# A change to a kernel

A Trainium2 kernel in raw Bass. Each change is traced through the code before it is run; then its result is given, and at the end why.

## The inputs

From the reference program:

~~~python
kernel_name = 'mk_flamingo_gated_d2_seqx_r4_70f2af'
~~~

The reference program's inputs, by name, type and shape:

~~~text
x: float32 [4, 512, 256]
ctx_1024: float32 [4, 64, 256]
mask_1x1xSxS2_ik0: int32 [1, 1, 512, 64]
g_xattn: float32 [2]
g_ffn: float32 [2]
L0_xattn_Wq: float32 [256, 256]
L0_xattn_Wk: float32 [256, 256]
L0_xattn_Wv: float32 [256, 256]
L0_xattn_Wo: float32 [256, 256]
L0_ffn_Wr: float32 [256, 8]
L0_ffn_br: float32 [8]
L0_ffn_W1: float32 [8, 256, 1024]
L0_ffn_b1: float32 [8, 1024]
L0_ffn_W2: float32 [8, 1024, 512]
L0_ffn_b2: float32 [8, 512]
L0_ffn_W3: float32 [8, 512, 256]
L0_ffn_b3: float32 [8, 256]
L1_xattn_Wq_w: float32 [256, 256]
L1_xattn_Wq_b: float32 [256]
L1_xattn_Wk_w: float32 [256, 256]
L1_xattn_Wk_b: float32 [256]
L1_xattn_Wv_w: float32 [256, 256]
L1_xattn_Wv_b: float32 [256]
L1_xattn_Wo_w: float32 [256, 256]
L1_xattn_Wo_b: float32 [256]
L1_ffn_gate_w: float32 [2, 256]
L1_ffn_w1: float32 [2, 256, 1024]
L1_ffn_b1: float32 [2, 1024]
L1_ffn_w2: float32 [2, 1024, 256]
L1_ffn_b2: float32 [2, 256]
L1_ffn_sw1: float32 [256, 1024]
L1_ffn_sb1: float32 [1024]
L1_ffn_sw2: float32 [1024, 256]
L1_ffn_sb2: float32 [256]
~~~

## The kernel

This version passes the check below. Parts that the changes do not touch are left out, as marked.

~~~python
import numpy as np
from contextlib import ExitStack
import concourse.bass as bass
from concourse import mybir
F32 = mybir.dt.float32
F32R = mybir.dt.float32r
BF16 = mybir.dt.bfloat16
I32 = mybir.dt.int32
ALU = mybir.AluOpType
ACT = mybir.ActivationFunctionType
AX = mybir.AxisListType
B, S, D = 4, 512, 256
KEYS = 64
HEADS = 16
HD = D // HEADS
P = 128
T = B * S
NT = T // P
TB = S // P
C = D // P
PAIRS = HEADS // 2
HPC = HEADS // C
E0, F1, F2 = 8, 1024, 512
E1, FH = 2, 1024
# ... lines 25 to 37 left out
def f32(ap):
    return ap.bitcast(F32)
# ... lines 40 to 86 left out
def sigmoid_attention(nc, k, io):
    QUADS = PAIRS // C
# ... lines 89 to 93 left out
    ctx = ExitStack()
    with ctx:
        def sb(name, shape, dt=F32):
            return ctx.enter_context(nc.sbuf_tensor(f"a_{name}", shape, dt))
        def sem(name):
            k["spent"].append(nc.alloc_semaphore(name=f"a_{name}"))
            return k["spent"][-1]
        w_raw, ctx_raw = k["w_raw"], k["ctx_raw"]
        w_hi, w_lo = sb("w_hi", [P, 4, C, D], F32R), sb("w_lo", [P, 4, C, D], F32R)
        kT = sb("kT", [P, C, B, KEYS])
        kz_hi, kz_lo = (sb(n, [P, C, B, PAIRS // C, 2, KEYS], F32R) for n in ("kz_hi", "kz_lo"))
        odd = sb("odd", [P, 2])
        vz = sb("vz", [P, B, PAIRS, 2 * HD])
# ... lines 107 to 125 left out
        c_ld, ctxh_ok, ctxl_ok = sem("c_ld"), sem("ctxh_ok"), sem("ctxl_ok")
        wh_ok, wl_ok, kp_done, kT_ok, odd_ok, kzh_ok, kzl_ok = (
            sem(n) for n in ("wh_ok", "wl_ok", "kp_done", "kT_ok", "odd_ok", "kzh_ok", "kzl_ok"))
        vp_done, vz_ok, vz0, kz0 = sem("vp_done"), sem("vz_ok"), sem("vz0"), sem("kz0")
# ... lines 130 to 142 left out
        ps = k["ps"]
        block = ctx.enter_context(nc.Block(no_gpsimd_drain=True))
# ... lines 145 to 171 left out
        def _(pool):
# ... lines 173 to 185 left out
            flat = f32(kz_lo[:].rearrange("p c b r a n -> p (c b r a n)"))
# ... lines 187 to 233 left out
        def _(act):
# ... lines 235 to 255 left out
            flat = kz_hi[:].rearrange("p c b r a n -> p (c b r a n)").rearrange("p (a n) -> p a n", n=P)
# ... lines 257 to 262 left out
            def normalised(q, b, out, done):
                for i in range(HALF):
                    last = nc.scalar.activation(out[:, i, :], k["x"][:, b * TB + i, :], ACT.Identity,
                                                bias=ln_shift[:, q, i:i + 1], scale=ln_rstd[:, q, i:i + 1])
# ... lines 267 to 318 left out
        def _(dve):
# ... lines 320 to 338 left out
            def norm_1(b):
                dve.wait_ge(x_ld[b], 16)
                statistics(b, 0)
# ... lines 342 to 383 left out
            def weights_lo(n, w):
                dve.wait_ge(wh_ok, n + 1)
                nc.vector.tensor_tensor(w_lo[:, w], w_raw[:, w], f32(w_hi[:, w]), ALU.subtract).then_inc(wl_ok, 1)
            dve.wait_ge(mk_ok, 2)
            nc.vector.tensor_reduce(odd[:], k["head_rows"][:].rearrange("p (j a) -> p a j", a=2), AX.X, ALU.add).then_inc(odd_ok, 1)
            norm_1(0)
            dve.wait_ge(odd_ok, 1)
            dve.wait_ge(ctxh_ok, 1)
            nc.vector.tensor_tensor(ctx_lo[:].rearrange("p c b t n -> p (c b) t n"),
                                    ctx_raw[:].rearrange("p c b n -> p (c b) n")[:, :, None, :].to_broadcast([P, C * B, 2, KEYS]),
                                    f32(ctx_hi[:].rearrange("p c b t n -> p (c b) t n")), ALU.subtract).then_inc(ctxl_ok, 1)
# ... lines 395 to 397 left out
            def spread_lo(j):
                for a in range(2):
                    dve.wait_ge(kzh_ok, 2 * j + a + 1)
                    r = slice(2 * HD * j, 2 * HD * (j + 1))
                    hi, lo = (t[r, :, :, j, a, :].rearrange("p c b n -> p (c b) n") for t in (kz_hi, kz_lo))
                    nc.vector.scalar_tensor_tensor(out=lo, in0=kT[r].rearrange("p c b n -> p (c b) n"), scalar=odd[r, a:a + 1], in1=f32(hi),
                                                   op0=ALU.mult, op1=ALU.subtract).then_inc(kzl_ok, 1)
# ... lines 405 to 415 left out
            for b in range(B):
                dve.wait_ge(vp_done, C * (b % C + 1))
                src = ps[:, 6 + b % C, b // C * D:(b // C + 1) * D].rearrange("p (j a d) -> p j a d", a=2, d=HD)
# ... lines 419 to 421 left out
                last.then_inc(vz_ok, 1)
# ... lines 423 to 446 left out
        def _(pe):
# ... lines 448 to 503 left out
            def scores(b, pairs):
                for j in pairs:
# ... lines 506 to 509 left out
                    if n < QUADS:
                        pe.wait_ge(kzl_ok, 2 * r + 2)
                    hi, lo = (t[:, c, b, r].rearrange("p a n -> p (a n)") for t in (kz_hi, kz_lo))
                    mm3(nc, ps[:, 4 + n % 2, :], hi, lo, qT_hi[:, b % 2, c], qT_lo[:, b % 2, c], True, True).then_inc(s_done, 1)
            def weighted(b, c):
                pe.wait_ge(p_ok, b * PAIRS + (c + 1) * QUADS)
                if b == 0:
                    pe.wait_ge(vz_ok, B)
# ... lines 518 to 533 left out
            pe.wait_ge(ctxl_ok, 1)
# ... lines 535 to 539 left out
            last.then_inc(kp_done, 1)
            q_proj(0)
            pe.wait_ge(wl_ok, 3)
            for b in (0, 2, 1, 3):
# ... lines 544 to 546 left out
                last.then_inc(vp_done, 1)
            pe.wait_ge(kT_ok, 1)
            pe.wait_ge(ql_ok, 1)
            for s in range(B + 1):
# ... lines 551 to 564 left out
                if s < B:
                    weighted(s, 0)
                    scores(s, range(5, PAIRS))
# ... lines 568 to 580 left out
def softmax_attention(nc, k, io):
    NORMS = [(0, 0), (1, 0), (2, 0), (3, 0), (0, 1), (1, 1), (2, 1), (3, 1)]
    NTH = {n: i for i, n in enumerate(NORMS)}
    TICKS = NT + 2 * TB + 3
# ... lines 585 to 590 stand in the diff
            return ctx.enter_context(nc.sbuf_tensor(f"s_{name}", shape, dt))
        def sem(name):
            return ctx.enter_context(nc.semaphore(f"s_{name}"))
        kz_hi, kz_lo, vz, w_raw = k["kz_hi"], k["kz_lo"], k["vz"], k["w_raw"]
# ... lines 595 to 602 left out
        bq, bo = sb("bq", [P, C]), sb("bo", [P, D])
        bo_hi, bo_lo, ones_r = sb("bo_hi", [P, D], F32R), sb("bo_lo", [P, D], F32R), sb("ones_r", [P, P], F32R)
        rw, rw_hi, rw_lo = sb("rw", [P, C, E1]), sb("rw_hi", [P, C, E1], F32R), sb("rw_lo", [P, C, E1], F32R)
        mask_i, cap = sb("mask_i", [P, TB, KEYS], I32), sb("cap", [P, TB, KEYS])
        sc = sb("sc", [P, 3, HEADS, KEYS])
        top = sb("top", [P, 2, HEADS])
        pT = sb("pT", [P, PAIRS, S])
# ... lines 610 to 612 left out
        c_ld, cst_ok, cap_ok, bo0 = sem("c_ld"), sem("cst_ok"), sem("cap_ok"), sem("bo0")
        wh_ok, wl_ok = sem("wh_ok"), sem("wl_ok")
        yg_ok = [sem(f"yg_ok{b}") for b in range(B)]
        xa_ok = sem("xa_ok")
# ... lines 617 to 623 left out
        y_done, y_used, lg_done, lg_ok = (sem(n) for n in ("y_done", "y_used", "lg_done", "lg_ok"))
        fb_ld, f1_ld, f2_ld = sem("fb_ld"), [sem(f"f1_ld{h}") for h in range(2)], [sem(f"f2_ld{h}") for h in range(2)]
        f1h_ok, f1l_ok, f2h_ok, f2l_ok = (sem(n) for n in ("f1h_ok", "f1l_ok", "f2h_ok", "f2l_ok"))
        u_hb, u_relu, u_hh, u_hl, u_y, u_used = (sem(n) for n in ("u_hb", "u_relu", "u_hh", "u_hl", "u_y", "u_used"))
        WQ, WO = range(2)
        ps = k["ps"]
# ... lines 630 to 662 stand in the diff
        @block.gpsimd
        def _(pool):
            def gather(b):
# ... lines 666 to 676 stand in the diff
                    nc.gpsimd.tensor_tensor(sc[:, n % 3], sc[:, n % 3], top[:, n % 2, :, None].to_broadcast([P, HEADS, KEYS]),
                                            ALU.subtract).then_inc(sub_ok, 1)
                if 1 <= n < NT + 1:
# ... lines 680 to 685 stand in the diff
                q = NTH[b, kind]
                act.wait_ge(rs_ok, q + 1)
                for i in range(TB):
                    last = nc.scalar.activation(out[:, i, :], k["x"][:, b * TB + i, :], ACT.Identity,
                                                bias=ln_shift[:, q, i:i + 1], scale=ln_rstd[:, q, i:i + 1])
                last.then_inc(done, 1)
            def norm_1(b):
                if b:
                    act.wait_ge(t1_done, b)
                norm(b, 0, xq, n1_ok)
            def transposed_hi(b, done, ok):
                act.wait_ge(done, b + 1)
                nc.scalar.activation(k["xT_hi"][:, :, b * S:(b + 1) * S], ps[:, 0:2, :], ACT.Copy).then_inc(ok, 1)
            def q_hi(b):
# ... lines 700 to 702 left out
                for m in range(C):
                    last = nc.scalar.activation(qT_hi[:, b % 2, m], ps[:, 2 + m, :], ACT.Identity, bias=bq[:, m:m + 1])
                last.then_inc(qh_ok, 1)
            def hidden(u):
                for m in range(MH):
# ... lines 708 to 711 left out
                    nc.scalar.activation(u32[:, m % TB, :], ps[:, 6 + m % 2, 0:SLOT], ACT.Relu,
                                         bias=k["fb1"][:, E1 * MH + m:E1 * MH + m + 1]).then_inc(u_relu, 1)
            nc.scalar.activation(ctx_hi, k["ctx_raw"][:, :, :, None, :].to_broadcast([P, C, B, 2, KEYS]), ACT.Copy).then_inc(ctxh_ok, 1)
            act.wait_ge(k["wa_ld"], 32)
            for w in range(2):
                nc.scalar.activation(kw_hi[:, w], w_raw[:, w], ACT.Copy).then_inc(kwh_ok, 1)
            for w in range(2):
                nc.scalar.activation(w_hi[:, w], w_raw[:, 2 + w], ACT.Copy).then_inc(wh_ok, 1)
# ... lines 720 to 738 stand in the diff
            norm_1(1)
            transposed_hi(1, t1_done, th1_ok)
            for n in range(TICKS):
# ... lines 742 to 744 left out
                if r == 3 and 0 <= b - 1 < B:
# ... lines 746 to 748 left out
                    nc.scalar.activation(oT_hi[:], ps[:, 2:4, :], ACT.Copy).then_inc(oh_ok, 1)
                if 1 <= n < NT + 1:
                    act.wait_ge(sub_ok, n)
                    nc.scalar.activation(sc[:, (n - 1) % 3], sc[:, (n - 1) % 3], ACT.Exp, scale=SCALE).then_inc(p_ok, 1)
                if 2 <= n < NT + 2:
# ... lines 754 to 757 left out
                    nc.scalar.activation(pT[:, :, i * P:(i + 1) * P], ps[:, 4:6, :].rearrange("p a (j q) -> p (a j) q", q=P),
                                         ACT.Copy).then_inc(pc_ok, 1)
                if r == 0 and 0 <= b - 3 < B:
# ... lines 761 to 766 stand in the diff
                    transposed_hi(b + 2, t1_done, th1_ok)
                if n == NT:
                    act.wait_ge(s_done, NT)
                    for h in range(2):
                        act.wait_ge(f2_ld[h], 16)
                        nc.scalar.activation(sw2_hi(h), f32(sw2_lo(h)), ACT.Copy).then_inc(f2h_ok, 1)
                if n in FIRST:
                    hidden(FIRST[n])
        @block.vector
        def _(dve):
# ... lines 777 to 793 left out
            def norm_1(b):
                dve.wait_ge(yg_ok[b], 16 * TB)
# ... lines 796 to 801 stand in the diff
                dve.wait_ge(th, b + 1)
                nc.vector.tensor_tensor(k["xT_lo"][:, :, b * S:(b + 1) * S], ps[:, 0:2, :],
                                        f32(k["xT_hi"][:, :, b * S:(b + 1) * S]), ALU.subtract).then_inc(tl, 1)
            def q_lo(b):
                dve.wait_ge(qh_ok, b + 1)
                for m in range(C):
                    last = nc.vector.scalar_tensor_tensor(out=qT_lo[:, b % 2, m], in0=ps[:, 2 + m, :], scalar=bq[:, m:m + 1],
                                                          in1=f32(qT_hi[:, b % 2, m]), op0=ALU.add, op1=ALU.subtract)
                last.then_inc(ql_ok, 1)
            def bounded(n):
# ... lines 812 to 814 left out
                nc.vector.scalar_tensor_tensor(out=sc[:, n % 3], in0=ps[:, 6:8, :].rearrange("p c (h n) -> p (c h) n", h=HPC), scalar=MASKED,
                                               in1=cap[:, n % TB, None, :].to_broadcast([P, HEADS, KEYS]),
# ... lines 817 to 820 left out
                nc.vector.tensor_reduce(top[:, n % 2], sc[:, n % 3], AX.X, ALU.max).then_inc(mx_ok, 1)
            def reciprocals(n):
# ... lines 823 to 825 left out
                nc.vector.tensor_reduce(den[:, n % 2], sc[:, n % 3], AX.X, ALU.add).then_inc(den_ok, 1)
# ... lines 827 to 834 left out
            def logits(b):
                dve.wait_ge(lg_done, b + 1)
                nc.vector.tensor_copy(k["lg1"][:, b * TB:(b + 1) * TB, :],
                                      ps[:, 0, 0:TB * E1].rearrange("p (i e) -> p i e", e=E1)).then_inc(lg_ok, 1)
            def hidden(u):
                if u:
                    dve.wait_ge(u_y, HALVES * u)
                for m in range(MH):
# ... lines 843 to 846 left out
                    nc.vector.tensor_tensor(uh_lo[:, m], u32[:, m % TB, :], f32(uh_hi[:, m]), ALU.subtract).then_inc(u_hl, 1)
            def add_shared(u):
                for t in range(HALVES):
                    dve.wait_ge(u_y, HALVES * u + t + 1)
                    x_tile = k["x"][:, u * HALVES + t, :]
                    nc.vector.scalar_tensor_tensor(out=x_tile, in0=ps[:, 4 + t, 0:D], scalar=k["tg"][:, 3:4], in1=x_tile,
                                                   op0=ALU.mult, op1=ALU.add).then_inc(u_used, 1)
            nc.vector.tensor_reduce(odd[:], k["head_rows"][:].rearrange("p (j a) -> p a j", a=2), AX.X, ALU.add).then_inc(odd_ok, 1)
            dve.wait_ge(ctxh_ok, 1)
            nc.vector.tensor_tensor(ctx_lo.rearrange("p c b t n -> p (c b) t n"),
                                    k["ctx_raw"][:].rearrange("p c b n -> p (c b) n")[:, :, None, :].to_broadcast([P, C * B, 2, KEYS]),
                                    f32(ctx_hi.rearrange("p c b t n -> p (c b) t n")), ALU.subtract).then_inc(ctxl_ok, 1)
            for w in range(2):
                dve.wait_ge(kwh_ok, w + 1)
                nc.vector.tensor_tensor(kw_lo[:, w], w_raw[:, w], f32(kw_hi[:, w]), ALU.subtract).then_inc(kwl_ok, 1)
            for w in range(2):
# ... lines 863 to 875 stand in the diff
            nc.vector.memset(cap[:, 0, :], 1.0).then_inc(cst_ok, 1)
            dve.wait_ge(cst_ok, 3)
            nc.vector.tensor_tensor(rw_lo[:], rw[:], f32(rw_hi[:]), ALU.subtract).then_inc(cst_ok, 1)
            nc.vector.tensor_tensor(bo_lo[:], bo[:], f32(bo_hi[:]), ALU.subtract).then_inc(cst_ok, 1)
            nc.vector.tensor_copy(ones_r[:].rearrange("p (a n) -> p a n", a=2), cap[:, 0:1, :].to_broadcast([P, 2, KEYS])).then_inc(cst_ok, 1)
            dve.wait_ge(cst_ok, 6)
            nc.vector.tensor_scalar(cap[:], mask_i[:], 0.0, HUGE - MASKED, ALU.not_equal, ALU.mult).then_inc(cap_ok, 1)
# ... lines 883 to 903 stand in the diff
                if n < NT:
                    bounded(n)
# ... lines 906 to 909 left out
                if r == 0:
                    if 0 <= b - 3 < B:
                        transposed_lo(b - 3, th2_ok, tl2_ok)
                    if b + 2 < B:
                        norm_1(b + 2)
# ... lines 915 to 922 left out
                if r == 3:
                    if b + 2 < B:
                        transposed_lo(b + 2, th1_ok, tl1_ok)
# ... lines 926 to 935 stand in the diff
                    add_shared(SECOND[n - 1])
        @block.tensor
        def _(pe):
# ... lines 939 to 946 left out
            def q_proj(b):
# ... lines 948 to 953 left out
                for m in range(C):
                    for c in range(C):
                        w = slice(m * P, (m + 1) * P)
# ... lines 957 to 970 left out
            def probs_T(n):
                if n == 0:
                    pe.wait_ge(vz_ok, B)
# ... lines 974 to 1011 left out
            def first_layer(u):
                pe.wait_ge(tl2_ok, u * SLOT // S + 1)
                pe.wait_ge(f1l_ok, 2)
# ... lines 1015 to 1026 left out
            def second_layer(u):
                pe.wait_ge(f2l_ok, 2)
                for t in range(HALVES):
# ... lines 1030 to 1033 left out
                    r = slice(t * P, (t + 1) * P)
                    for j in range(MH):
                        if t == 0:
                            pe.wait_ge(u_hl, u * MH + j + 1)
                        d = slice(j % 4 * D, (j % 4 + 1) * D)
                        last = mm3(nc, ps[:, 4 + t, 0:D], uh_hi[:, j, r], uh_lo[:, j, r],
                                   sw2_hi(j // 4)[:, d], sw2_lo(j // 4)[:, d], j == 0, j == MH - 1)
                    last.then_inc(u_y, 1)
            pe.wait_ge(ctxl_ok, 1)
            pe.wait_ge(kwl_ok, 1)
            for m in range(C):
                for c in range(C):
                    w = slice(m * P, (m + 1) * P)
                    last = mm3(nc, ps[:, 2 + m, 0:B * KEYS], kw_hi[:, 0, c, w], kw_lo[:, 0, c, w],
                               ctx_hi[:, c, :, 0, :], ctx_lo[:, c, :, 0, :], c == 0, c == C - 1)
            last.then_inc(kp_done, 1)
            pe.wait_ge(kwl_ok, 2)
            for b in range(B):
                for c in range(C):
                    last = mm3(nc, value_rows(b), ctx_hi[:, c, b].rearrange("p t n -> p (t n)"),
                               ctx_lo[:, c, b].rearrange("p t n -> p (t n)"), kw_hi[:, 1, c, :], kw_lo[:, 1, c, :], c == 0, c == C - 1)
                last.then_inc(vp_done, 1)
            input_T(0)
            pe.wait_ge(kT_ok, 1)
            q_proj(0)
            pe.wait_ge(cst_ok, 6)
            pe.wait_ge(kzl_ok, 2 * QUADS)
            scores(0)
            input_T(1)
            for n in range(TICKS):
                b, r = divmod(n, TB)
                if r == 2 and 0 <= b - 1 < B:
                    weighted(b - 1)
# ... lines 1067 to 1101 left out
def routing_steps(nc, k, L, sb, sem):
# ... lines 1103 to 1121 left out
    seen = sb("seen", [P, E + 1])
# ... lines 1123 to 1126 left out
        sem(n) for n in ("r_chain", "consts", "oh_ok", "pre_ok", "pos_ok", "scat", "meta_ok"))
    if L:
        exp_step = sem("exp_step")
    ps = k["ps"]
# ... lines 1131 to 1152 left out
    def on_dve(dve, between=lambda step: None):
# ... lines 1154 to 1165 left out
        if L:
            link(nc.vector.tensor_reduce(top[:], lg[:], AX.X, ALU.max))
            nc.vector.tensor_tensor(eq[:], lg[:], top[:, :, None].to_broadcast([P, NT, E]), ALU.subtract).then_inc(exp_step, 1)
# ... lines 1169 to 1211 left out
def experts_phase(nc, k, io):
    BL = M1 + M2
    ctx = ExitStack()
    with ctx:
        def sb(name, shape, dt=F32):
            return ctx.enter_context(nc.sbuf_tensor(f"e_{name}", shape, dt))
        def sem(name):
            return ctx.enter_context(nc.semaphore(f"e_{name}"))
# ... lines 1220 to 1239 left out
        b_ld, w1_ld, w3_ld, xg_ld, y_st = (sem(n) for n in ("b_ld", "w1_ld", "w3_ld", "xg_ld", "y_st"))
        w1h_ok, w1l_ok, w2h_ok, w2l_ok, w3h_ok, w3l_ok = (sem(n) for n in ("w1h_ok", "w1l_ok", "w2h_ok", "w2l_ok", "w3h_ok", "w3l_ok"))
        gt_done, gh_ok, gl_ok, hb_done = (sem(n) for n in ("gt_done", "gh_ok", "gl_ok", "hb_done"))
        gelu_ok, hh_ok, hl_ok, y_done, y_used = (sem(n) for n in ("gelu_ok", "hh_ok", "hl_ok", "y_done", "y_used"))
        ps, meta, xs, ys = k["ps"], k["meta0"], k["xs0"], k["ys0"]
        kz_hi, kz_lo, vz = k["kz_hi"], k["kz_lo"], k["vz"]
        LAST, UNITS = B - 1, T // SLOT
        r_top, r_posf = sb("r_top", [P, TB]), sb("r_posf", [P, TB])
        r_eq, r_place = sb("r_eq", [P, TB, E0]), sb("r_place", [P, TB, E0])
        r_oh = sb("r_oh", [P, TB, E0], BF16)
        step, over = sb("r_step", [P, UNITS]), sb("r_over", [P, E0, UNITS])
        slots, some, ends, seen, ones, word = (sb(n, [P, w]) for n, w in (
            ("r_slots", E0), ("r_some", E0), ("r_ends", E0 + 1), ("r_prior", E0 + 1), ("r_ones", E0), ("r_word", E0)))
# ... lines 1253 to 1255 left out
        bounds, posy = sb("r_bounds", [P, E0]), sb("r_posy", [P, NT])
        after, gone = sb("r_after", [P, NT, E0]), sb("r_gone", [P, NT])
# ... lines 1258 to 1264 stand in the diff
            sp.wait_ge(meta_ok, 2)
            with sp.Fori(0, E0) as e:
                n0, n1, v = slots_of(nc, sp, meta, e, SLOTS0)
                with sp.If(n0 < n1):
# ... lines 1269 to 1271 left out
                    for h in range(2):
                        sp.wait_ge(w2l_ok, v * M2 + (h + 1) * M2 // 2)
                        cols = slice(h * M2 // 2, (h + 1) * M2 // 2)
# ... lines 1275 to 1278 left out
            for which in range(2):
                for f in range(E1 + 1):
                    sp.dma_start(k["fw"][which, f], io["fw"][which, f]).then_inc(fw_st, 16)
            sp.wait_ge(fw_st, 16 * 2 * (E1 + 1))
        @block.gpsimd
        def _(pool):
            def bucket_of(s):
                block = pool.value_load(rows[0:1, bass.ds(s, 1)], min_val=0, max_val=E0 * UNITS)
                return xs[bass.ds(block * SLOT, SLOT), :].rearrange("(t p) d -> p t d", p=P)
# ... lines 1288 to 1332 left out
        @block.scalar
        def _(act):
            def slot(s, v=None):
                for m in range(BL):
                    act.wait_ge(hb_done, s * BL + m + 2)
                    act.wait_ge(hl_ok, s * BL + m + 1)
                    nc.scalar.activation(h32[:, m % RING], ps[:, HIDDEN_BANKS[m % RING], 0:SLOT], ACT.Gelu,
                                         bias=be[:, m:m + 1]).then_inc(gelu_ok, 1)
                    if v is not None and m in W2_AT:
                        i = W2_AT.index(m)
                        if i % 2 == 0:
                            act.wait_ge(w2_ld[i // 2], 16 * v + 16)
                        nc.scalar.activation(w2_hi[:, i], w2_raw[:, i], ACT.Copy).then_inc(w2h_ok, 1)
                    if v is not None and m == W3_AT:
                        act.wait_ge(w3_ld, 16 * v + 16)
                        act.wait_ge(y_done, (s + 1) * HALVES + 1)
                        nc.scalar.activation(w3_hi[:], w3_raw[:], ACT.Copy).then_inc(w3h_ok, 1)
                    if m == M1 - 1:
                        transposed(s + 1)
            def transposed(s):
                act.wait_ge(gt_done, s + 1)
                nc.scalar.activation(gT_hi[:], ps[:, 0, :].rearrange("p (c n) -> p c n", c=C), ACT.Copy).then_inc(gh_ok, 1)
            act.sem_inc(gelu_ok, RING)
            none = k["ident"][:, None, :]
            for t in (kz_hi, kz_lo):
                flat = t[:].rearrange("p b c n -> p (b c n)").rearrange("p (a n) -> p a n", n=P)
                nc.scalar.activation(flat, none.to_broadcast([P, B * C * HPC * KEYS // P, P]), ACT.Copy, scale=0.0)
            flat = vz[:].rearrange("p b j d -> p (b j d)").rearrange("p (a n) -> p a n", n=P)
            nc.scalar.activation(flat, none.to_broadcast([P, B * PAIRS * 2 * HD // P, P]), ACT.Copy, scale=0.0)
            act.wait_ge(zero_ok, 1)
            act.wait_ge(meta_ok, 2)
            with act.Fori(0, E0) as e:
                n0, n1, v = slots_of(nc, act, meta, e, SLOTS0)
                with act.If(n0 < n1):
# ... lines 1367 to 1369 left out
                    for h in range(1, W1Q):
                        w = slice(h * Q1, (h + 1) * Q1)
                        nc.scalar.activation(w1_hi[:, w], w1_raw[:, w], ACT.Copy).then_inc(w1h_ok, 1)
# ... lines 1373 to 1382 left out
        @block.vector
        def _(dve):
            def transposed(s):
                dve.wait_ge(gh_ok, s + 1)
                nc.vector.tensor_tensor(gT_lo[:], ps[:, 0, :].rearrange("p (c n) -> p c n", c=C), f32(gT_hi[:]),
                                        ALU.subtract).then_inc(gl_ok, 1)
# ... lines 1389 to 1394 left out
            def slot(s, v, first):
                for m in range(BL):
# ... lines 1397 to 1400 left out
                    nc.vector.tensor_tensor(h_lo[:, m], h32[:, m % RING], f32(h_hi[:, m]), ALU.subtract).then_inc(hl_ok, 1)
                    if m == FINISH_AT:
                        finish(s, v + 1 if first else v + 2)
                    if first and m in W2_AT:
                        i = W2_AT.index(m)
                        dve.wait_ge(w2h_ok, v * M2 + i + 1)
                        nc.vector.tensor_tensor(w2_lo[:, i], w2_raw[:, i], f32(w2_hi[:, i]), ALU.subtract).then_inc(w2l_ok, 1)
                    if first and m == W3_AT:
                        dve.wait_ge(w3h_ok, v + 1)
                        nc.vector.tensor_tensor(w3_lo[:], w3_raw[:], f32(w3_hi[:]), ALU.subtract).then_inc(w3l_ok, 1)
# ... lines 1411 to 1454 left out
            with dve.Fori(0, E0) as e:
                n0, n1, v = slots_of(nc, dve, meta, e, SLOTS0)
                with dve.If(n0 < n1):
# ... lines 1458 to 1462 left out
                    for h in range(W1Q):
# ... lines 1464 to 1468 left out
                        nc.vector.tensor_tensor(w1_lo[:, w], w1_raw[:, w], f32(w1_hi[:, w]), ALU.subtract).then_inc(w1l_ok, 1)
# ... lines 1470 to 1532 left out
def last_ffn_phase(nc, k, io, out):
    FF = E1 + 1
    UNITS = T // SLOT
    PB = UNITS // B
    ctx = ExitStack()
    with ctx:
        def sb(name, shape, dt=F32):
            return ctx.enter_context(nc.sbuf_tensor(f"f_{name}", shape, dt))
        def sem(name):
            return ctx.enter_context(nc.semaphore(f"f_{name}"))
# ... lines 1543 to 1553 left out
        first_lo = [[r1_lo[:, 0, h] for h in range(2)], [r1_lo[:, 1, h] for h in range(2)], [k["sw1_lo"](h) for h in range(2)]]
        keys = k["kz_lo"][:].rearrange("p b c n -> p b (c n)")
        second_hi = [[keys[:, h] for h in range(2)], [r2_hi[:, h] for h in range(2)], [k["sw2_hi"](h) for h in range(2)]]
        second_lo = [[keys[:, 2 + h] for h in range(2)], [r2_lo[:, h] for h in range(2)], [k["sw2_lo"](h) for h in range(2)]]
        def w1(f, c, cols):
            return first_hi[f][c][:, cols], first_lo[f][c][:, cols]
        def w2(f, j):
            cols = slice(j % 4 * D, (j % 4 + 1) * D)
            return second_hi[f][j // 4][:, cols], second_lo[f][j // 4][:, cols]
        b1, b2 = k["fb1"], sb("b2", [P, FF, D])
        rb = sb("rb", [P, E1 * MH])
        rb_hi, rb_lo = sb("rb_hi", [P, MH, P], F32R), sb("rb_lo", [P, MH, P], F32R)
        row = k["ctx_raw"][:].rearrange("p c b n -> p (c b n)").rearrange("p (e d) -> p e d", e=E1)
        gT_hi, gT_lo = sb("gT_hi", [P, C, SLOT], F32R), sb("gT_lo", [P, C, SLOT], F32R)
        RING = len(HIDDEN_BANKS)
        h32 = k["vz"][:].rearrange("p b j d -> p b (j d)")
        h_hi, h_lo = sb("h_hi", [P, MH, SLOT], F32R), sb("h_lo", [P, MH, SLOT], F32R)
        chain_s = sem("chain")
        b_ld, wh_ok, wl_ok, xg_ld, y_st, got, x_ok, o_st = (
            sem(n) for n in ("b_ld", "wh_ok", "wl_ok", "xg_ld", "y_st", "got", "x_ok", "o_st"))
        w_ld = [sem(f"w_ld{n}") for n in range(LOADS)]
        rb_ok, row_done = sem("rb_ok"), sem("row_done")
        gt_done, gh_ok, gl_ok, hb_done = (sem(n) for n in ("gt_done", "gh_ok", "gl_ok", "hb_done"))
        relu_ok, hh_ok, hl_ok, y_done, y_used = (sem(n) for n in ("relu_ok", "hh_ok", "hl_ok", "y_done", "y_used"))
# ... lines 1578 to 1584 stand in the diff
        @block.sync
        def _(sp):
            for n, (f, which, h) in enumerate(HALF):
                if n >= LOADS:
                    sp.wait_ge(w_ld[n % LOADS], 16 * (n // LOADS))
                sp.dma_start(f32(parts(n)[1]), k["fw"][which, f, :, h * CH:(h + 1) * CH]).then_inc(w_ld[n % LOADS], 16)
# ... lines 1591 to 1596 left out
        @block.gpsimd
        def _(pool):
# ... lines 1599 to 1607 left out
            for e in range(E1):
# ... lines 1609 to 1613 left out
            pool.wait_ge(y_st, n1 * 16 + 16)
            pool.wait_ge(gt_done, n1 + 1)
            pool.wait_ge(tick_ok, 1)
# ... lines 1617 to 1622 stand in the diff
        def _(act):
            def weights_hi(n):
                act.wait_ge(w_ld[n % LOADS], 16 * (n // LOADS + 1))
                hi, lo = parts(n)
                nc.scalar.activation(hi, f32(lo), ACT.Copy).then_inc(wh_ok, 1)
            def hidden(q, f, between=lambda m: None):
                for m in range(MH):
                    act.wait_ge(hb_done, q * MH + m + 1)
                    act.wait_ge(hl_ok, q * MH + m + 1)
                    nc.scalar.activation(h32[:, m % RING], ps[:, HIDDEN_BANKS[m % RING], 0:SLOT], ACT.Relu,
                                         bias=b1[:, f * MH + m:f * MH + m + 1]).then_inc(relu_ok, 1)
                    between(m)
            def transposed(s):
                act.wait_ge(gt_done, s + 1)
                nc.scalar.activation(gT_hi[:], ps[:, 0, :].rearrange("p (c n) -> p c n", c=C), ACT.Copy).then_inc(gh_ok, 1)
            act.sem_inc(relu_ok, RING)
            route.act(act)
            for u in range(PB):
                hidden(u, E1, lambda m: weights_hi(u * MH // 2 + m // 2) if m % 2 else None)
            transposed(0)
            act.wait_ge(route.meta_ok, 2)
            for e in range(E1):
# ... lines 1645 to 1653 left out
        def _(dve):
# ... lines 1655 to 1659 left out
            def weights_lo(n):
                dve.wait_ge(wh_ok, n + 1)
                hi, lo = parts(n)
                nc.vector.tensor_tensor(lo, f32(lo), f32(hi), ALU.subtract).then_inc(wl_ok, 1)
            def transposed(s):
                dve.wait_ge(gh_ok, s + 1)
                nc.vector.tensor_tensor(gT_lo[:], ps[:, 0, :].rearrange("p (c n) -> p c n", c=C), f32(gT_hi[:]),
                                        ALU.subtract).then_inc(gl_ok, 1)
            def hidden(q, between=lambda m: None):
                for m in range(MH):
# ... lines 1670 to 1673 left out
                    nc.vector.tensor_tensor(h_lo[:, m], h32[:, m % RING], f32(h_hi[:, m]), ALU.subtract).then_inc(hl_ok, 1)
                    between(m)
            def constant_hidden(e):
                rb_w = rb[:, e * MH:(e + 1) * MH, None].to_broadcast([P, MH, P])
                link(nc.vector.tensor_copy(rb_hi[:], rb_w))
                nc.vector.tensor_tensor(rb_lo[:], rb_w, f32(rb_hi[:]), ALU.subtract).then_inc(rb_ok, 1)
# ... lines 1680 to 1704 left out
            dve.wait_ge(row_done, E1)
# ... lines 1706 to 1718 left out
            for u in range(DONE + PB, UNITS):
                hidden(u - DONE + n1)
                if u == UNITS - 1:
                    dve.wait_ge(got, 16 * NT)
# ... lines 1723 to 1781 left out
def build(nc, io, out):
    ctx = ExitStack()
    with ctx:
        def sb(name, shape, dt=F32):
            return ctx.enter_context(nc.sbuf_tensor(name, shape, dt))
        k = {
            "ps": ctx.enter_context(nc.psum_tensor("psum", [P, 8, 512], F32)),
# ... lines 1789 to 1791 left out
            "head_rows": sb("head_rows", [P, HPC]),
# ... lines 1793 to 1805 left out
        k["scat0"] = ctx.enter_context(nc.semaphore("scat0"))
        k["wa_ld"], k["ctx_ld"] = (ctx.enter_context(nc.semaphore(n)) for n in ("wa_ld", "ctx_ld"))
        k["fw"] = nc.dram_tensor("fw", (2, E1 + 1, P, 2 * FH), F32, kind="Internal").ap()
        for n, rows in (("xs0", E0 * T + SLOT), ("ys0", (SLOTS0 + 2) * SLOT), ("xs1", (SLOTS1 + 1) * SLOT), ("ys1", (SLOTS1 + 1) * SLOT)):
            k[n] = nc.dram_tensor(n, (rows, D), F32, kind="Internal").ap()
        with ExitStack() as inner:
            def isb(name, shape, dt=F32):
                return inner.enter_context(nc.sbuf_tensor(name, shape, dt))
# ... lines 1814 to 1816 left out
        k["kz_hi"], k["kz_lo"] = (sb(n, [P, B, C, HPC * KEYS], F32R) for n in ("kz_hi", "kz_lo"))
        k["vz"] = sb("vz", [P, B, PAIRS, 2 * HD])
# ... lines 1819 to 1821 left out
        sw1_hi, sw1_lo = sb("sw1_hi", [P, C, FH], F32R), sb("sw1_lo", [P, C, FH], F32R)
# ... lines 1823 to 1874 left out
~~~

## The check

Each version is built for the chip and then run in the instruction-level simulator with its race detector on. The run must end, and the outputs must be finite and agree with the reference within bounds. A version can fail by a data race, a semaphore race, a deadlock, NaN or inf, wrong values, a read of memory that it has not written, or a refusal by the build. The simulator fills memory that was never written with NaN and refuses most reads of bytes that still belong to an earlier tile.

## Change 1, to the kernel above

~~~diff
--- before.py
+++ after.py
@@ -585,6 +585,7 @@
     FIRST = {NT: 0, NT + 3: 1, NT + 6: 2}
     SECOND = {NT + 1: 0, NT + 5: 1, NT + 7: 2}
     assert len(FIRST) == DRAIN_UNITS
+    W1_AT = [6, 10]
     ctx = ExitStack()
     with ctx:
         def sb(name, shape, dt=F32):
@@ -630,33 +631,36 @@
         kb_ld, ctxh_ok, ctxl_ok, kwh_ok, kwl_ok, kp_done, kT_ok, odd_ok, kzh_ok, kzl_ok, vp_done, vz_ok = (
             sem(n) for n in ("kb_ld", "ctxh_ok", "ctxl_ok", "kwh_ok", "kwl_ok", "kp_done", "kT_ok", "odd_ok", "kzh_ok", "kzl_ok",
                              "vp_done", "vz_ok"))
+        kTh_ok, kTl_ok = sem("kTh_ok"), sem("kTl_ok")
         bk, bv, odd = sb("bk", [P, C]), sb("bv", [P, D]), sb("odd", [P, 2])
         QUADS = PAIRS // C
         ctx_hi, ctx_lo = (k[n][:, 0, T // 2:].rearrange("p (c b t n) -> p c b t n", c=C, b=B, t=2) for n in ("xT_hi", "xT_lo"))
         kw_hi, kw_lo = (k[n][:, 1, T // 2:].rearrange("p (w c d) -> p w c d", w=2, c=C) for n in ("xT_hi", "xT_lo"))
-        kT = sc[:, 0].rearrange("p h n -> p (h n)")[:, 0:B * C * KEYS].rearrange("p (b c n) -> p b c n", b=B, c=C)
+        plain = sc[:].rearrange("p a h n -> p (a h n)")
+        kT, kT_hi, kT_lo = (plain[:, a * B * C * KEYS:(a + 1) * B * C * KEYS] for a in range(3))
         def of_head(t, j, a):
             h = 2 * j + a
             return t[2 * HD * j:2 * HD * (j + 1), :, :, h * KEYS:(h + 1) * KEYS].rearrange("p b c n -> p (b c) n")
         def value_rows(b):
             return ps[:, 4 + b % 2, b // 2 * D:(b // 2 + 1) * D]
-        def of_rows(j):
-            return kT[2 * HD * j:2 * HD * (j + 1)].rearrange("p b c n -> p (b c) n")
+        def of_rows(t, j):
+            return t[2 * HD * j:2 * HD * (j + 1)].rearrange("p (m n) -> p m n", n=KEYS)
         CLD = 16 * 3
         sw1_hi, sw1_lo, sw2_hi, sw2_lo = k["sw1_hi"], k["sw1_lo"], k["sw2_hi"], k["sw2_lo"]
-        block = ctx.enter_context(nc.Block())
+        block = ctx.enter_context(nc.Block(no_gpsimd_drain=True))
         @block.sync
         def _(sp):
             sp.dma_start(bk[:], io["bk"]).then_inc(kb_ld, 16)
             sp.dma_start(bv[:], io["bv"]).then_inc(kb_ld, 16)
-            for h in range(2):
-                sp.dma_start(f32(sw1_lo(h)), k["fw"][0, E1, :, h * FH:(h + 1) * FH]).then_inc(f1_ld[h], 16)
             sp.wait_ge(bo0, 1)
             sp.dma_start(bo[0:1, :], io["bo"]).then_inc(c_ld, 16)
             sp.dma_start(mask_i[:], io["mask"]).then_inc(c_ld, 16)
             sp.dma_start(rw[:], io["rw"][1]).then_inc(c_ld, 16)
             sp.dma_start(bq[:], io["bq"]).then_inc(fb_ld, 16)
             sp.dma_start(k["fb1"][:], io["fb1"]).then_inc(fb_ld, 16)
+            sp.wait_ge(xa_ok, 1)
+            for h in range(2):
+                sp.dma_start(f32(sw1_lo(h)), k["fw"][0, E1, :, h * FH:(h + 1) * FH]).then_inc(f1_ld[h], 16)
             sp.wait_ge(s_done, NT // 2)
             for h in range(2):
                 sp.dma_start(f32(sw2_lo(h)), k["fw"][1, E1, :, h * FH:(h + 1) * FH]).then_inc(f2_ld[h], 16)
@@ -666,11 +670,19 @@
                 for t in range(b * TB, (b + 1) * TB):
                     pool.indirect_dma_start(out=k["xn"][:, t, :], out_offset=None, in_=k["ys0"],
                                             in_offset=bass.IndirectOffsetOnAxis(ap=k["back0"][:, t:t + 1], axis=0)).then_inc(yg_ok[b], 16)
+            nc.gpsimd.memset(bo[:], 0.0).then_inc(bo0, 1)
             gather(0)
-            nc.gpsimd.memset(bo[:], 0.0).then_inc(bo0, 1)
+            pool.wait_ge(yg_ok[0], 16 * TB)
             gather(1)
+            pool.wait_ge(kTl_ok, 1)
+            pool.wait_ge(odd_ok, 1)
+            for j in range(QUADS):
+                for a in range(2):
+                    r = slice(2 * HD * j, 2 * HD * (j + 1))
+                    nc.gpsimd.tensor_tensor(of_head(kz_lo, j, a), of_rows(kT_lo, j),
+                                            odd[r, a:a + 1, None].to_broadcast([2 * HD, B * C, KEYS]), ALU.mult).then_inc(kzl_ok, 1)
+            pool.wait_ge(yg_ok[1], 16 * TB)
             gather(2)
-            gather(3)
             for n in range(NT + 1):
                 if n < NT:
                     pool.wait_ge(mx_ok, n + 1)
@@ -680,6 +692,16 @@
                     pool.wait_ge(sum_ok, n)
                     nc.gpsimd.tensor_tensor(sc[:, (n - 1) % 3], sc[:, (n - 1) % 3],
                                             rden[:, (n - 1) % 2, :, None].to_broadcast([P, HEADS, KEYS]), ALU.mult).then_inc(nm_ok, 1)
+                if n == 1:
+                    pool.wait_ge(yg_ok[2], 16 * TB)
+                    gather(3)
+                if n in W1_AT:
+                    h = W1_AT.index(n)
+                    pool.wait_ge(f1h_ok, h + 1)
+                    nc.gpsimd.tensor_tensor(sw1_lo(h), f32(sw1_lo(h)), f32(sw1_hi(h)), ALU.subtract).then_inc(f1l_ok, 1)
+            for h in range(2):
+                pool.wait_ge(f2h_ok, h + 1)
+                nc.gpsimd.tensor_tensor(sw2_lo(h), f32(sw2_lo(h)), f32(sw2_hi(h)), ALU.subtract).then_inc(f2l_ok, 1)
         @block.scalar
         def _(act):
             def norm(b, kind, out, done):
@@ -720,19 +742,18 @@
             act.wait_ge(kp_done, 1)
             act.wait_ge(kb_ld, 32)
             for m in range(C):
-                last = nc.scalar.activation(kT[:, :, m, :], ps[:, 2 + m, 0:B * KEYS].rearrange("p (b n) -> p b n", b=B), ACT.Identity,
-                                            bias=bk[:, m:m + 1])
+                last = nc.scalar.activation(kT.rearrange("p (b c n) -> p b c n", b=B, c=C)[:, :, m, :],
+                                            ps[:, 2 + m, 0:B * KEYS].rearrange("p (b n) -> p b n", b=B), ACT.Identity, bias=bk[:, m:m + 1])
             last.then_inc(kT_ok, 1)
             act.wait_ge(kT_ok, 1)
+            nc.scalar.activation(kT_hi.bitcast(F32R), kT, ACT.Copy).then_inc(kTh_ok, 1)
+            act.wait_ge(kTh_ok, 1)
             act.wait_ge(odd_ok, 1)
             for j in range(QUADS):
                 for a in range(2):
                     r = slice(2 * HD * j, 2 * HD * (j + 1))
-                    nc.scalar.activation(of_head(kz_hi, j, a), of_rows(j), ACT.Copy, scale=odd[r, a:a + 1]).then_inc(kzh_ok, 1)
+                    nc.scalar.activation(of_head(kz_hi, j, a), of_rows(kT_hi, j), ACT.Copy, scale=odd[r, a:a + 1]).then_inc(kzh_ok, 1)
             norm_1(0)
-            for h in range(2):
-                act.wait_ge(f1_ld[h], 16)
-                nc.scalar.activation(sw1_hi(h), f32(sw1_lo(h)), ACT.Copy).then_inc(f1h_ok, 1)
             transposed_hi(0, t1_done, th1_ok)
             act.wait_ge(fb_ld, 32)
             q_hi(0)
@@ -761,6 +782,10 @@
                     transposed_hi(b - 3, t2_done, th2_ok)
                 if r == 1 and b + 2 < B:
                     norm_1(b + 2)
+                if n + 2 in W1_AT:
+                    h = W1_AT.index(n + 2)
+                    act.wait_ge(f1_ld[h], 16)
+                    nc.scalar.activation(sw1_hi(h), f32(sw1_lo(h)), ACT.Copy).then_inc(f1h_ok, 1)
                 if r == 2 and 0 <= b - 2 < B:
                     norm(b - 2, 1, k["xn"][:, (b - 2) * TB:(b - 1) * TB, :], n2_ok)
                 if r == 3 and b + 2 < B:
@@ -796,6 +821,9 @@
                 xb = k["x"][:, b * TB:(b + 1) * TB, :]
                 nc.vector.scalar_tensor_tensor(out=xb, in0=k["xn"][:, b * TB:(b + 1) * TB, :], scalar=k["tg"][:, 2:3],
                                                in1=xb, op0=ALU.mult, op1=ALU.add).then_inc(xa_ok, 1)
+                if b == 0:
+                    dve.wait_ge(kTh_ok, 1)
+                    nc.vector.tensor_tensor(kT_lo, kT, kT_hi, ALU.subtract).then_inc(kTl_ok, 1)
                 dve.wait_ge(xa_ok, b + 1)
                 statistics(b, 0)
             def transposed_lo(b, th, tl):
@@ -863,13 +891,15 @@
                 dve.wait_ge(wh_ok, w + 1)
                 nc.vector.tensor_tensor(w_lo[:, w], w_raw[:, 2 + w], f32(w_hi[:, w]), ALU.subtract).then_inc(wl_ok, 1)
             norm_1(0)
-            dve.wait_ge(odd_ok, 1)
-            for j in range(QUADS):
+            dve.wait_ge(kb_ld, 32)
+            dve.wait_ge(vp_done, B)
+            for b in range(B):
+                src = value_rows(b).rearrange("p (j a d) -> p j a d", a=2, d=HD)
                 for a in range(2):
-                    dve.wait_ge(kzh_ok, 2 * j + a + 1)
-                    r = slice(2 * HD * j, 2 * HD * (j + 1))
-                    nc.vector.scalar_tensor_tensor(out=of_head(kz_lo, j, a), in0=of_rows(j), scalar=odd[r, a:a + 1],
-                                                   in1=f32(of_head(kz_hi, j, a)), op0=ALU.mult, op1=ALU.subtract).then_inc(kzl_ok, 1)
+                    r = slice(a * KEYS, (a + 1) * KEYS)
+                    last = nc.vector.tensor_tensor(vz[r, b, :, a * HD:(a + 1) * HD], src[r, :, a, :],
+                                                   bv[r, :].rearrange("p (j a d) -> p j a d", a=2, d=HD)[:, :, a, :], ALU.add)
+                last.then_inc(vz_ok, 1)
             dve.wait_ge(c_ld, CLD)
             nc.vector.tensor_copy(rw_hi[:], rw[:]).then_inc(cst_ok, 1)
             nc.vector.tensor_copy(bo_hi[:], bo[:]).then_inc(cst_ok, 1)
@@ -883,21 +913,9 @@
             dve.wait_ge(cap_ok, 1)
             nc.vector.tensor_scalar(cap[:], cap[:], MASKED, None, ALU.add).then_inc(cap_ok, 1)
             transposed_lo(0, th1_ok, tl1_ok)
-            dve.wait_ge(kb_ld, 32)
-            dve.wait_ge(vp_done, B)
-            for b in range(B):
-                src = value_rows(b).rearrange("p (j a d) -> p j a d", a=2, d=HD)
-                for a in range(2):
-                    r = slice(a * KEYS, (a + 1) * KEYS)
-                    last = nc.vector.tensor_tensor(vz[r, b, :, a * HD:(a + 1) * HD], src[r, :, a, :],
-                                                   bv[r, :].rearrange("p (j a d) -> p j a d", a=2, d=HD)[:, :, a, :], ALU.add)
-                last.then_inc(vz_ok, 1)
+            norm_1(1)
             dve.wait_ge(fb_ld, 32)
             q_lo(0)
-            norm_1(1)
-            for h in range(2):
-                dve.wait_ge(f1h_ok, h + 1)
-                nc.vector.tensor_tensor(sw1_lo(h), f32(sw1_lo(h)), f32(sw1_hi(h)), ALU.subtract).then_inc(f1l_ok, 1)
             dve.wait_ge(cap_ok, 2)
             for n in range(TICKS):
                 b, r = divmod(n, TB)
@@ -926,10 +944,6 @@
                     if 0 <= b - 1 < B:
                         dve.wait_ge(oh_ok, b)
                         nc.vector.tensor_tensor(oT_lo[:], ps[:, 2:4, :], f32(oT_hi[:]), ALU.subtract).then_inc(ol_ok, 1)
-                if n == NT:
-                    for h in range(2):
-                        dve.wait_ge(f2h_ok, h + 1)
-                        nc.vector.tensor_tensor(sw2_lo(h), f32(sw2_lo(h)), f32(sw2_hi(h)), ALU.subtract).then_inc(f2l_ok, 1)
                 if n in FIRST:
                     hidden(FIRST[n])
                 if n - 1 in SECOND:
@@ -1258,7 +1272,7 @@
         consts, r_link, r_oh_ok, r_ranked, r_pos_ok, meta_ok, rows_ok = (
             sem(n) for n in ("consts", "r_link", "r_oh_ok", "r_ranked", "r_pos_ok", "meta_ok", "rows_ok"))
         CONSTS = UNITS + SLOTS0 + 1 + E0 + 4
-        block = ctx.enter_context(nc.Block())
+        block = ctx.enter_context(nc.Block(no_gpsimd_drain=True))
         @block.sync
         def _(sp):
             sp.dma_start(b12[:], io["b12"]).then_inc(b_ld, 16)
@@ -1578,7 +1592,7 @@
         ps, meta, xs, ys = k["ps"], k["meta1"], k["xs1"], k["ys1"]
         HALF = [(f, which, h) for f, which in ((0, 1), (1, 1), (0, 0), (1, 0)) for h in range(2)]
         route = routing_steps(nc, k, 1, sb, sem)
-        block = ctx.enter_context(nc.Block())
+        block = ctx.enter_context(nc.Block(no_gpsimd_drain=True))
         def parts(n):
             f, which, h = HALF[n]
             return (second_hi[f][h], second_lo[f][h]) if which else (first_hi[f][h], first_lo[f][h])
@@ -1617,6 +1631,8 @@
             nc.gpsimd.tensor_tensor(tick[:, 1:2], tick[:, 0:1], tick[:, 0:1], ALU.add).then_inc(tick_ok, 1)
             pool.wait_ge(tick_ok, 2)
             for t in range(NT):
+                if t % 4 == 0 and t:
+                    pool.wait_ge(got, 16 * t)
                 pool.indirect_dma_start(out=yg[:, t, :], out_offset=None, in_=ys,
                                         in_offset=bass.IndirectOffsetOnAxis(ap=k["pos1"][:, t:t + 1], axis=0)).then_inc(got, 16)
         @block.scalar
~~~

### Trace

1. The diff in order.
   - `W1_AT = [6, 10]`, and semaphores `kTh_ok`, `kTl_ok`.
   - `kT`, `kT_hi`, `kT_lo` become three 512-float pieces of `sc`; `of_rows` takes a tensor.
   - `no_gpsimd_drain=True` on three blocks.
   - SP: the `sw1_lo` loads move behind `xa_ok` 1.
   - Pool: `bo` memset first, gathers paced by `yg_ok`, `kz_lo` made here, and the `sw1_lo` and `sw2_lo` residuals too.
   - ACT: a rounded `kT_hi`, `kz_hi` from it, and `sw1_hi` moved to ticks 4 and 8.
   - DVE: `kT_lo` inside `norm_1(0)`, `vz` earlier, `norm_1(1)` before `q_lo(0)`, and the `kz_lo`, `sw1_lo` and `sw2_lo` work removed.
   - Last FFN: the gathers wait on `got` every four tiles.

2. Shapes. `sc` is [128, 3, 16, 64], so `plain` has 3072 floats per partition. `B * C * KEYS` = 512, so `kT` is 0..511, `kT_hi` 512..1023 (both in slot 0) and `kT_lo` 1024..1535 (slot 1). The `(b c n)` view has strides 128, 64, 1, and `of_rows` gives [32, 8, 64]. `of_head` merges b and c of `kz_*` with strides 1024 and 512, also [32, 8, 64], in the same (b, c) order. `odd[r, a:a + 1, None]` is [32, 1, 1] broadcast to the same shape. Starts are partitions 0, 32, 64, 96. All operands are in SBUF, so Pool is a legal place for them.

3. Values. ACT writes `kT_hi.bitcast(F32R)`, a rounded copy, and `kT_lo = kT - kT_hi`. `odd` selects between two heads. With `odd` at 0 or 1, multiplying each part gives the same split as before: `kz_hi` takes an already rounded value and `kz_lo` takes the residual. Rows outside the 32 are zeroed in the experts phase by the `kz_hi, kz_lo` loop, which is untouched.

4. Order of the split. ACT does `wait_ge(kT_ok, 1)`, writes `kT_hi`, then `wait_ge(kTh_ok, 1)` before reading it. DVE waits `kTh_ok` 1, which covers `kT` as well. Pool waits `kTl_ok` 1 and `odd_ok` 1. Each read of a fresh result has a completion wait.

5. Can PE read `kz_hi` too early? Previously DVE waited for every `kzh_ok` before each `kzl_ok`, so `kzl_ok` 8 implied `kz_hi`. Pool now waits for no `kzh_ok`, and PE still has only `pe.wait_ge(kzl_ok, 2 * QUADS)` before `scores(0)`. Another path is needed. PE's `input_T(0)` and `q_proj(0)` come first. The DVE instruction that produces `tl1_ok` waits `th1_ok`, from ACT's `transposed_hi(0)`, issued after all eight `kz_hi` writes. `ql_ok` 1 likewise follows `qh_ok` 1, also later on ACT. The Trainium skill calls the ScalarE queue strict FIFO, and `last.then_inc` in this code relies on the last write covering earlier ones. `scores(0)` cannot use `qT` without that chain; its own wait lines are left out. The hazard closes through the query projection.

6. Can `bounded` overwrite the key scratch while it is read? `bounded(0)` writes slot 0. DVE's own read of `kT` and `kT_hi` is complete at `cap_ok` 2, which DVE waits for before its loop, and ACT's reads of `kT_hi` are complete at `qh_ok` 1, which `q_lo(0)` waits for. `bounded(1)` writes slot 1; Pool's reads of `kT_lo` are complete at `kzl_ok` 8, which PE takes before any score. Both reuses are ordered. Whether `statistics` borrows slot 1 is in lines left out.

7. Startup cycle check. DVE in `norm_1(0)` waits `kTh_ok`, needing ACT's `kT`, needing `kp_done`, needing `ctxl_ok` and `kwl_ok` 1, all issued earlier by DVE, and `kb_ld` 32 from SP's first two loads. ACT meets `rs_ok` only after `kz_hi`. Pool needs `kTl_ok` only after `gather(0)` and `gather(1)` are issued, so DVE's wait on `yg_ok[0]` and its later `norm_1(1)` can be met. SP needs `xa_ok` 1 only after issuing the constants. No cycle forms.

8. The moved `vz`. DVE waits `kb_ld` 32 and `vp_done` 4. PE issues the four value groups before `input_T(0)` and never waits there for DVE beyond `kwl_ok` 2, already issued. Values lie in banks 4 and 5; all four groups are finished before the first read, and `probs_T(0)` waits `vz_ok` 4. PE meanwhile fills banks 0 and 1. No bank is shared.

9. Gathers. Each wait is for 64 on a semaphore with exactly four gathers, so a full count means all have landed, as the Trainium skill's DMA page requires. `gather(2)` precedes Pool's loop; DVE uses it at n = 0. `gather(3)` is issued at Pool n = 1, after `mx_ok` 2 and `sum_ok` 1; DVE first needs it in `norm_1(3)` at n = 4, by which time those counts come from earlier ticks. The final phase waits `got` at 64, 128, 192 with exactly 4, 8, 12 issued; DVE waits 256.

10. `sw1`. ACT's `n + 2 in W1_AT` gives n = 4 (h 0) and n = 8 (h 1). Pool at n = 6 waits `f1h_ok` 1, at n = 10 waits 2. ACT at tick 4 needs `sub_ok` 4 (Pool trip 3) and the transpose of tile 2 (`nm_ok` 3, trip 3). ACT at tick 8 needs trip 7 at most. Both lie before Pool's wait. The in-place subtract follows ACT's read, and `first_layer` waits `f1l_ok` 2.

11. `sw2`. ACT produces `f2h_ok` at n = 16 after its `exp` of tile 15. Pool trip 16 needs `sum_ok` 16, whose reciprocal DVE issues before its tail work `add_shared`. Pool then makes `f2l_ok` 2, which `second_layer` waits for. DVE's `hidden(0)` needs `first_layer` and ACT's `hidden(0)`, not `second_layer`. The tail progresses.

12. Missing Pool drain. In the softmax block, Pool's last products are awaited: `nm_ok`, `f2l_ok` 2 by PE, `yg_ok[3]` by DVE. In the last phase `got` is awaited in full. For the experts block, Pool's lines are left out, so its final waits cannot be confirmed. The attention block already uses the same option.

13. Remaining points. `bo` is zeroed before `bo0` releases its DMA. `fb_ld` is signalled ahead of the new SP wait. Pool now writes F32R outputs; the Trainium skill does not say whether that is restricted.

14. Forecast: no fault is established. The riskiest new access is PE's read of `kz_hi` without `kzh_ok`, closed by `transposed_hi(0)` and `q_hi(0)` following those writes on ACT. Residual risk lies in the experts block's unseen Pool ending and unseen uses of `sc`. A pass is expected.

Verdict before the run: it passes the check (chance of passing: 76 in 100).

### Result

The version failed with a data race.

~~~text
RaceCondition: Serialization hazard (Pool instruction with Q7 core 2 reading SBUF partitions 32-47 then Pool instruction with Q7 core 0 reading SBUF partitions 32-47): the earlier instruction completes at semaphore $110 >= 64 and engine Pool has only waited for $110 >= 0 when the current instruction issues; two Q7 cores both reading, or both writing, the same 16 SBUF partitions at the same time can corrupt data and hang the Pool engine (seen on trn2 hardware). Make the Pool engine wait for the earlier instruction's completion before it issues the current one.
Earlier instruction:
I-2816 :  PL DMACopy out=[dt.float32@x_norm_set+1792:[[4096, 128], [1, 256]]] in=[dt.float32@ys0_set:[[256, 4352], [1, 256]], dt.int32@pos1_set+7:[[16, 128], [1, 1]], R[Pool_last_index_2814]] queue=qPoolDynamic mode=Copy oob_is_err=True cce_op=AluOpType.bypass single_packet=False ant_dge_precooked=False  update:S[s_yg_ok1]+=16
Current instruction:
I-2821 :  PL TensorTensor out=[dt.float32r@kz_lo_set+131200:[[4096, 32], [512, 8], [1, 64]]] in=[dt.float32@s_sc_set+99328:[[3072, 32], [1, 512]], dt.float32@s_odd_set+64:[[2, 32], [0, 8], [0, 64]]] op=AluOpType.mult  update:S[s_kzl_ok]++1
~~~

## Trying a fix

The earlier line is the last index gather of `gather(1)` (`pos1_set+7`, `s_yg_ok1`); $110 >= 64 is its `16 * TB`. The current line is the `kz_lo` product for j = 1, a = 0: 131200 = 32 * 4096 + 128. Its operands start at partition 32, so core 0 serves 32-47, which core 2 served for the gather. The change put the products on Pool before `pool.wait_ge(yg_ok[1], 16 * TB)`, so that wait must precede them. The same slip stands twice nearby. `gather(2)` and the full-height loop follow the offset products with no `kzl_ok` wait; eight products need count `2 * QUADS`. The full-height `memset` of `bo` writes 32-47 through core 2, and Pool never waits `bo0`. Waits at these seams keep the work on Pool.

~~~diff
--- before.py
+++ after.py
@@ -675,4 +675,6 @@
             pool.wait_ge(yg_ok[0], 16 * TB)
             gather(1)
+            pool.wait_ge(bo0, 1)
+            pool.wait_ge(yg_ok[1], 16 * TB)
             pool.wait_ge(kTl_ok, 1)
             pool.wait_ge(odd_ok, 1)
@@ -682,5 +684,5 @@
                     nc.gpsimd.tensor_tensor(of_head(kz_lo, j, a), of_rows(kT_lo, j),
                                             odd[r, a:a + 1, None].to_broadcast([2 * HD, B * C, KEYS]), ALU.mult).then_inc(kzl_ok, 1)
-            pool.wait_ge(yg_ok[1], 16 * TB)
+            pool.wait_ge(kzl_ok, 2 * QUADS)
             gather(2)
             for n in range(NT + 1):
~~~

Every full-height Pool access completes before the first offset product, and all eight products complete before Pool reads full height again. The waits count only earlier Pool work: 1, 64 and 8 are exact totals, so no new cycle forms, and the gathers already landed before `gather(2)`. Left over are faults this message may hide: unseen uses of `sc` in `statistics`, the experts block's Pool ending without a drain, and the `kz_hi` order through ACT. A pass is likelier than not. Chance of passing: 77 in 100.

The patched version passed the check.

The run confirms that the added waits close the reported pair and that no other fault fails the check; the patched version was not run on a chip. The patch cures the fault and gives up the overlap of `gather(1)` with the products. The `bo0` and `kzl_ok` waits were not tested alone. On "`gather(2)` and the full-height loop": the loop was already ordered, through `mx_ok` and PE's `pe.wait_ge(kzl_ok, 2 * QUADS)`, provided that `bounded` waits for the scores in its left-out lines; of these two, only `gather(2)` was exposed.

## Why change 1 failed

By the message, two Q7 cores may not both read, or both write, the same 16 SBUF partitions at once; the hazard is real on trn2 and can corrupt data and hang the Pool engine. The Trainium skill's GPSIMD page adds that consecutive Pool instructions are no barrier between cores. Before the change DVE made `kz_lo`, so no product starting at partition 32, 64 or 96 stood among these gathers.

The trace in hindsight. Step 2 stopped short: "Starts are partitions 0, 32, 64, 96. All operands are in SBUF, so Pool is a legal place for them." It never asked which Q7 core serves a slice that starts at 32. Step 9 then checked only consumers of the gathers: "Each wait is for 64 on a semaphore with exactly four gathers". It passed over what Pool issues between `gather(1)` and its wait.

The printed diff showed the difference: `yg_ok[0]` is awaited before `gather(1)`, but `yg_ok[1]` only below the loop over `r = slice(2 * HD * j, 2 * HD * (j + 1))`. Step 4 listed `kTl_ok` and `odd_ok` as Pool's waits, which cover the data but not the DMAs in flight.

Step 5's chain for `kz_hi` is unchanged in the patched version, which passed. Step 14 went wrong in naming that read by PE as the riskiest new access and in forecasting a pass.

To carry over. When Pool compute runs on a partition slice that does not start at 0, map Q7 cores from the slice's start and check every Pool instruction that may be in flight with it, issued before or after it, indirect DMAs included. Where two different cores both read, or both write, the same 16 partitions, the earlier instruction must complete before the later one issues, for example by a wait on its semaphore, through a chain of waits or by an explicit drain.
